# A change to a kernel

A Trainium2 kernel in Tile for eight cores. Each change is traced through the code before it is run; then its result is given, and at the end why.

## The inputs

From the reference program:

~~~python
kernel_name = 'mk_adaln_d1_jaxref_r8_43ea11'
~~~

The reference program's inputs, by name, type and shape, before any split over the cores:

~~~text
L0_attn_x: bfloat16 [4, 512, 256]
L0_attn_wq: bfloat16 [256, 256]
L0_attn_wk: bfloat16 [256, 64]
L0_attn_wv: bfloat16 [256, 64]
L0_attn_wo: bfloat16 [256, 256]
L0_ffn_gate_w: bfloat16 [16, 256]
L0_ffn_expert_up_w: bfloat16 [16, 352, 256]
L0_ffn_expert_down_w: bfloat16 [16, 256, 176]
L0_ffn_shared_up_w: bfloat16 [704, 256]
L0_ffn_shared_down_w: bfloat16 [256, 352]
L0_c: bfloat16 [4, 256]
L0_wmod: bfloat16 [256, 1536]
~~~

## The kernel

This version passes the check below.

~~~python
import contextlib
import math
import ml_dtypes
import numpy as np
import concourse.bass as bass
from concourse import mybir
from concourse.kernels.custom_comms.operand import get_peer_info
from concourse.libnrt import PhysicalAddress, logical_to_physical_core_id
ACT = mybir.ActivationFunctionType
ALU = mybir.AluOpType
AX = mybir.AxisListType
BF = mybir.dt.bfloat16
F32 = mybir.dt.float32
REPEAT = 2
GROUPS = [list(range(8))]
def input_shard_spec():
    return {
        "L0_attn_x": (("core_a", "core_b"), None, None),
        "L0_c": (("core_a", "core_b"), None),
    }
def _tables():
    f = np.arange(64)[None, :]
    p = np.arange(128)[:, None]
    masks = np.stack([2 * f + j >= p for j in range(2)]).astype(np.float32)
    ident = np.eye(128, dtype=np.float32)
    ones8 = np.zeros((128, 4, 32), np.float32)
    for i in range(4):
        ones8[:, i, 8 * i : 8 * i + 8] = 1
    key = np.arange(256)[None, :]
    caps = np.stack([np.where(key <= 2 * p + j, 3.3e38, -3.3e38) for j in range(2)]).astype(np.float32)
    b = ml_dtypes.bfloat16
    return masks.astype(b), ident.astype(b), ones8.reshape(128, 128).astype(b), caps.astype(b)
def kernel(tc, ins, outs):
    nc = tc.nc
    out = outs[0]
    x, c = ins["L0_attn_x"], ins["L0_c"]
    wq, wk, wv, wo = (ins["L0_attn_" + n] for n in ("wq", "wk", "wv", "wo"))
    gate_w, eu, ed = ins["L0_ffn_gate_w"], ins["L0_ffn_expert_up_w"], ins["L0_ffn_expert_down_w"]
    su, sd, wmod = ins["L0_ffn_shared_up_w"], ins["L0_ffn_shared_down_w"], ins["L0_wmod"]
    np_mask, np_id, np_ones8, np_cap = _tables()
    d_mask, d_id = nc.inline_tensor(np_mask, name="t_mask"), nc.inline_tensor(np_id, name="t_id")
    d_ones8 = nc.inline_tensor(np_ones8, name="t_ones")
    d_cap = nc.inline_tensor(np_cap, name="t_cap")
    with (
        tc.sbuf_pool(name="w", bufs=1) as w,
        tc.sbuf_pool(name="st", bufs=4) as st,
        tc.sbuf_pool(name="pp", bufs=8) as pp,
        tc.psum_pool(name="ps", bufs=3) as ps,
        tc.psum_pool(name="pm", bufs=2) as pm,
        contextlib.ExitStack() as es,
    ):
        ET = mybir.EngineType
        es.enter_context(tc.manual_schedule(engines={ET.PE, ET.Activation, ET.DVE, ET.Pool, ET.SP}))
        def S():
            return ps.tile([128, 2, 512], F32, name="s")
        def M(dt=F32):
            return pm.tile([128, 512 if dt == F32 else 1024], dt, name="m")
        xa = w.tile([128, 4, 256], BF, name="xa")
        xv = x[0].rearrange("(k p) d -> p k d", p=128)
        cT = w.tile([128, 2], BF, name="cT")
        wm = w.tile([128, 2, 1536], BF, name="wm")
        wmv = wmod[:, :].rearrange("(k p) n -> p k n", p=128)
        ident = w.tile([128, 128], BF, name="ident")
        ones8 = w.tile([128, 4, 32], BF, name="ones8")
        wqs = w.tile([128, 2, 288], BF, name="wqs")
        nc.vector.memzero(wqs[:, :, 256:288])
        wks = w.tile([128, 2, 64], BF, name="wks")
        wkp = w.tile([128, 2, 8, 32], BF, name="wkp")
        wvs = w.tile([128, 2, 64], BF, name="wvs")
        wos = w.tile([128, 2, 256], BF, name="wos")
        mask = w.tile([128, 64], BF, name="mask")
        cap = w.tile([128, 256], BF, name="cap")
        xo = w.tile([128, 2, 256], BF, name="xo")
        wdn = w.tile([128, 2, 16, 48], BF, name="wdn")
        sdn = w.tile([128, 2, 352], BF, name="sdn")
        gwT = w.tile([128, 2, 16], BF, name="gwT")
        suT = w.tile([128, 2, 704], BF, name="suT")
        euT = w.tile([128, 2, 5632], BF, name="euT")
        edT = w.tile([128, 1, 4096], BF, name="edT")
        nc.sync.dma_start(out=xa[:, 0:2], in_=xv[:, 0:2])
        nc.scalar.dma_start(out=cT[:], in_=c[0].rearrange("(k p) -> p k", p=128))
        nc.gpsimd.dma_start(out=ident[:], in_=d_id[:, :])
        nc.gpsimd.dma_start(out=ones8[:].rearrange("p a b -> p (a b)"), in_=d_ones8[:, :])
        nc.sync.dma_start(out=xa[:, 2:4], in_=xv[:, 2:4])
        nc.scalar.dma_start(out=wm[:, :, 0:512], in_=wmv[:, :, 0:512])
        nc.sync.dma_start(out=wks[:], in_=wk[:, :].rearrange("(k p) n -> p k n", p=128))
        nc.sync.dma_start(out=wqs[:, :, 0:256], in_=wq[:, :].rearrange("(k p) n -> p k n", p=128))
        nc.sync.dma_start(out=wvs[:], in_=wv[:, :].rearrange("(k p) n -> p k n", p=128))
        j = nc.sync.partition_id() % 2
        jpe = nc.tensor.partition_id() % 2
        nc.sync.dma_start(out=mask[:], in_=d_mask[bass.ds(j, 1)].squeeze(0))
        nc.sync.dma_start(out=xo[:], in_=x[0].rearrange("(t p two) d -> two p t d", two=2, p=128)[bass.ds(j, 1)].squeeze(0))
        nc.sync.dma_start(out=wm[:, :, 512:1536], in_=wmv[:, :, 512:1536])
        nc.sync.dma_start(out=wos[:], in_=wo[:, :].rearrange("(k p) n -> p k n", p=128))
        nc.sync.dma_start(out=sdn[:], in_=sd[:, :].rearrange("(k p) n -> p k n", p=128))
        for k in range(2):
            nc.sync.dma_start(out=wdn[:, k], in_=ed[:, k * 128 : (k + 1) * 128, 128:176].rearrange("e p i -> p e i"))
        nc.sync.dma_start(out=cap[:], in_=d_cap[bass.ds(j, 1)].squeeze(0))
        nc.sync.dma_start_transpose(out=gwT[:], in_=gate_w[:, :])
        nc.sync.dma_start_transpose(out=suT[:], in_=su[:, :])
        nc.sync.dma_start_transpose(out=euT[:], in_=eu[:, :, :].flatten_outer_dims())
        nc.sync.dma_start_transpose(out=edT[:], in_=ed[:, :, :].flatten_outer_dims()[:, 0:128])
        warm = w.tile([128, 512], BF, name="warm")
        nc.vector.memzero(warm[:])
        dum = w.tile([128, 2], F32, name="dum")
        nc.scalar.activation(dum[:], warm[:, 0:2], ACT.Exp)
        nc.vector.memzero(wkp[:])
        ebase = w.tile([128, 16], F32, name="ebase")
        mhalf = w.tile([128, 4], F32, name="mhalf")
        onec = w.tile([128, 1], BF, name="onec")
        nc.gpsimd.memset(onec[:], 1.0)
        gs = w.tile([128, 2, 8], F32, name="gs")
        cwb = w.tile([128, 2, 128], BF, name="cwb")
        nc.gpsimd.memset(mhalf[:], -0.5)
        nc.gpsimd.memset(ebase[:], math.e)
        nc.gpsimd.memset(gs[:], -1e30)
        nc.gpsimd.memset(cwb[:], 0.0)
        vpad = w.tile([128, 4, 8, 160], BF, name="vpad")
        nc.vector.memzero(vpad[:, 0:2].rearrange("p k g c -> p (k g c)").bitcast(F32))
        nc.gpsimd.memset(vpad[:, 2:4].rearrange("p k g c -> p (k g c)").bitcast(F32), 0.0)
        pw = M()
        def dummies(n):
            for _ in range(n):
                nc.tensor.matmul(pw[:], lhsT=warm[:, 0:128], rhs=warm[:], start=True, stop=True)
        dummies(14)
        sc = w.tile([128, 2], F32, name="sc")
        nc.scalar.activation(sc[:], cT[:], ACT.Exp, scale=-1.0)
        nc.vector.tensor_scalar_add(sc[:], sc[:], 1.0)
        nc.vector.reciprocal(sc[:], sc[:])
        scb = w.tile([128, 2, 128], BF, name="scb")
        scv = w.tile([128, 2], BF, name="scv")
        nc.vector.tensor_mul(scv[:], sc[:], cT[:])
        mods = w.tile([128, 8], F32, name="mods")
        def mod_mm(m0):
            p = M()
            for a in range(2):
                for dc in range(2):
                    for k in range(2):
                        o = (m0 + a) * 256 + dc * 128
                        nc.tensor.matmul(
                            p[:, 2 * a + dc : 2 * a + dc + 1], lhsT=wm[:, k, o : o + 128], rhs=scv[:, k : k + 1],
                            start=(k == 0), stop=(k == 1),
                        )
            return p
        def mod_evac(dst, p):
            nc.vector.tensor_copy(dst[:, 0:2], p[:, 0:2])
            nc.vector.tensor_scalar_add(dst[:, 2:4], p[:, 2:4], 1.0)
        def ln_stats(src, n):
            stt = st.tile([128, n, 6], F32, name="lnst")
            agg = st.tile([128, n, 2], F32, name="lnag")
            for b in range(n):
                nc.vector.bn_stats(out=stt[:, b], in_=src[:, b])
            for b in range(n):
                nc.vector.bn_aggr(out=agg[:, b], in_=stt[:, b])
            rs = st.tile([128, n], F32, name="lnrs")
            nc.vector.tensor_scalar_add(rs[:], agg[:, :, 1], 1e-5)
            nc.gpsimd.tensor_tensor(rs[:], rs[:], mhalf[:, 0:n], op=ALU.pow)
            return agg, rs
        def ln_norm(dst, src, n, agg, rs):
            for b in range(n):
                nc.vector.tensor_scalar(
                    dst[:, b], src[:, b], agg[:, b, 0:1], rs[:, b : b + 1], op0=ALU.subtract, op1=ALU.mult
                )
        xn = w.tile([128, 4, 256], BF, name="xn")
        hT = w.tile([128, 2, 256, 2], BF, name="hT")
        hflat = hT[:].rearrange("p c f two -> p c (f two)")
        QT = w.tile([128, 2, 2, 4, 128], BF, name="QT")
        KT = w.tile([128, 2, 512], BF, name="KT")
        def h_transpose(hf):
            if hf == 0:
                pt = ps.tile([128, 2, 1024], BF, name="s")
            else:
                pt = M(BF)[:].rearrange("p (c n) -> p c n", c=2)
            for dc in range(2):
                for kb in range(2):
                    nc.tensor.transpose(
                        pt[:, dc, kb * 128 : (kb + 1) * 128],
                        xn[:, 2 * hf + kb, dc * 128 : (dc + 1) * 128], ident[:],
                    )
            return pt
        def h_evac(hf, pt, dc, eng):
            o, i = hflat[:, dc, hf * 256 : (hf + 1) * 256], pt[:, dc, 0:256]
            if eng == "v":
                nc.vector.tensor_scalar(o, i, mods[:, 2 + dc : 3 + dc], mods[:, dc : dc + 1], op0=ALU.mult, op1=ALU.add)
            else:
                nc.scalar.activation(o, i, ACT.Identity, scale=mods[:, 2 + dc : 3 + dc], bias=mods[:, dc : dc + 1])
        def qk_mm(hf, t):
            p = S()
            for k in range(2):
                nc.tensor.matmul(
                    p[0:128, 1, 0:256], lhsT=wkp[:, k, 4 * t : 4 * t + 4].rearrange("p g d -> p (g d)")[:, 0:128],
                    rhs=hflat[:, k, hf * 256 : (hf + 1) * 256], start=(k == 0), stop=(k == 1),
                )
            for i in range(4):
                o = t * 128 + i * 8
                for k in range(2):
                    nc.tensor.matmul(
                        p[0:128, 0, i * 128 : (i + 1) * 128], lhsT=wqs[:, k, o : o + 128],
                        rhs=hT[:, k, hf * 128 : (hf + 1) * 128, bass.ds(jpe, 1)].squeeze(2),
                        start=(k == 0), stop=(k == 1),
                    )
            return p
        def kB_mm():
            p = M()
            for t in range(2):
                for k in range(2):
                    nc.tensor.matmul(
                        p[0:128, t * 256 : (t + 1) * 256],
                        lhsT=wkp[:, k, 4 * t : 4 * t + 4].rearrange("p g d -> p (g d)")[:, 0:128],
                        rhs=hflat[:, k, 256:512], start=(k == 0), stop=(k == 1),
                    )
            return lambda: nc.vector.tensor_copy(KT[0:128, :, 256:512], p[0:128].rearrange("p (t n) -> p t n", t=2))
        def qB_mm(t):
            p = M()
            for i in range(4):
                o = t * 128 + i * 8
                for k in range(2):
                    nc.tensor.matmul(
                        p[0:128, i * 128 : (i + 1) * 128], lhsT=wqs[:, k, o : o + 128],
                        rhs=hT[:, k, 128:256, bass.ds(jpe, 1)].squeeze(2), start=(k == 0), stop=(k == 1),
                    )
            return lambda: nc.vector.tensor_copy(QT[0:128, 1, t].rearrange("p i q -> p (i q)"), p[0:128])
        def k_evac(hf, t, p):
            nc.vector.tensor_copy(KT[0:128, t, hf * 256 : (hf + 1) * 256], p[0:128, 1, 0:256])
        def q_evac(hf, t, p, eng):
            f = nc.vector.tensor_copy if eng == "v" else nc.scalar.copy
            f(QT[0:128, hf, t].rearrange("p i q -> p (i q)"), p[0:128, 0])
        def v_mm(hf):
            pv = M()
            for kb in range(2):
                for k in range(2):
                    nc.tensor.matmul(
                        pv[:, kb * 64 : (kb + 1) * 64],
                        lhsT=hflat[:, k, (2 * hf + kb) * 128 : (2 * hf + kb + 1) * 128], rhs=wvs[:, k],
                        start=(k == 0), stop=(k == 1),
                    )
            return pv
        def v_evac(hf, pv):
            vc = st.tile([128, 16, 8], BF, name="vc")
            nc.vector.tensor_copy(vc[:].rearrange("p a d -> p (a d)"), pv[:, 0:128])
            nc.gpsimd.tensor_copy(
                vpad[:, 2 * hf : 2 * hf + 2].rearrange("p k g (i c) -> p (k g) i c", c=40)[:, :, :, 0:8],
                vc[:].unsqueeze(2).broadcast_to((128, 16, 4, 8)),
            )
        scale = 1.0 / math.sqrt(8)
        yT = w.tile([128, 2, 2, 128], BF, name="yT")
        def scores(hf, t, kb, mid):
            nq = 64 if kb == 2 * hf + 1 else 128
            ss = []
            for rp in range(2):
                s = S()
                ss.append(s)
            for _ in range(REPEAT):
                for r in range(4):
                    nc.tensor.matmul(
                        ss[r // 2][:, r % 2, 0 : 4 * nq], lhsT=KT[32 * r : 32 * r + 32, t, kb * 128 : (kb + 1) * 128],
                        rhs=QT[32 * r : 32 * r + 32, hf, t, :, 128 - nq : 128], start=True, stop=True,
                    )
            res = []
            for rp in range(2):
                P = pp.tile([128, 2, 512], BF, name="P")
                nc.scalar.activation(P[:, :, 0 : 4 * nq], ss[rp][:, :, 0 : 4 * nq], ACT.Exp, scale=scale)
                if kb >= 2 * hf:
                    pd = P[:, :, 0 : 4 * nq].rearrange("p c (h q) -> p c h q", q=nq)[:, :, :, 0:64]
                    nc.vector.tensor_tensor(
                        pd, pd, mask[:].unsqueeze(1).unsqueeze(1).broadcast_to((128, 2, 4, 64)), op=ALU.mult
                    )
                res.append(P)
                if rp == 0 and mid is not None:
                    mid()
            return res
        def pv(hf, t, kb, Ps, nd, first, last):
            nq = 64 if kb == 2 * hf + 1 else 128
            for i in range(4):
                for a in range(2):
                    for r in range(4):
                        lhsT = vpad[:, kb, 4 * t + r, 32 * i : 32 * i + 32] if a == 0 else ones8[:, i]
                        nc.tensor.matmul(
                            nd[32 * r : 32 * r + 32, a * 256 + 128 - nq : a * 256 + 128], lhsT=lhsT,
                            rhs=Ps[r // 2][:, r % 2, i * nq : (i + 1) * nq],
                            start=(first and i == 0 and a == 0), stop=(last and i == 3),
                            tile_position=(0, 32 * r), skip_group_check=True,
                        )
        stray = w.tile([128, 4, 128], BF, name="stray")
        safe = w.tile([1, 1], mybir.dt.int32, name="safe")
        def check_range():
            pk = M()
            for n in range(4):
                nc.tensor.matmul(pk[0:1, 0:128], lhsT=onec[:], rhs=stray[:, n], start=(n == 0), stop=(n == 3))
            cnt = st.tile([1, 1], F32, name="cnt")
            def rest():
                nc.vector.tensor_reduce(cnt[:], pk[0:1, 0:128], axis=AX.X, op=ALU.add)
                nc.vector.tensor_scalar(safe[:], cnt[:], 0.0, None, op0=ALU.is_equal)
            return rest
        def safe_attention():
            yrow = w.tile([128, 256], BF, name="yrow")
            for hf in range(2):
                nk = 256 * (hf + 1)
                for t in range(2):
                    for r in range(4):
                        for i in range(4):
                            s = S()
                            nc.tensor.matmul(
                                s[:, 0, 0:nk], lhsT=QT[32 * r : 32 * r + 32, hf, t, i],
                                rhs=KT[32 * r : 32 * r + 32, t, 0:nk], start=True, stop=True,
                            )
                            sm = st.tile([128, 512], F32, name="f_s")
                            nc.vector.tensor_tensor(sm[:, nk - 256 : nk], s[:, 0, nk - 256 : nk], cap[:], op=ALU.min)
                            if hf:
                                nc.vector.tensor_copy(sm[:, 0:256], s[:, 0, 0:256])
                            mx = st.tile([128, 1], F32, name="f_m")
                            nc.vector.tensor_reduce(mx[:], sm[:, 0:nk], axis=AX.X, op=ALU.max)
                            nc.vector.tensor_scalar(mx[:], mx[:], -scale, None, op0=ALU.mult)
                            pr = st.tile([128, 512], BF, name="f_p")
                            nc.scalar.activation(pr[:, 0:nk], sm[:, 0:nk], ACT.Exp, scale=scale, bias=mx[:])
                            dn = st.tile([128, 1], F32, name="f_d")
                            nc.vector.tensor_reduce(dn[:], pr[:, 0:nk], axis=AX.X, op=ALU.add)
                            nc.vector.reciprocal(dn[:], dn[:])
                            pt = M(BF)
                            for kb in range(nk // 128):
                                nc.tensor.transpose(
                                    pt[:, kb * 128 : (kb + 1) * 128], pr[:, kb * 128 : (kb + 1) * 128], ident[:]
                                )
                            pT = st.tile([128, 512], BF, name="f_pt")
                            nc.vector.tensor_copy(pT[:, 0:nk], pt[:, 0:nk])
                            py = M()
                            for kb in range(nk // 128):
                                nc.tensor.matmul(
                                    py[:, 0:8], lhsT=pT[:, kb * 128 : (kb + 1) * 128], rhs=vpad[:, kb, 4 * t + r, 0:8],
                                    start=(kb == 0), stop=(kb == nk // 128 - 1),
                                )
                            o = 128 * t + 32 * r + 8 * i
                            nc.vector.tensor_scalar(yrow[:, o : o + 8], py[:, 0:8], dn[:], None, op0=ALU.mult)
                pt = M(BF)
                for t in range(2):
                    nc.tensor.transpose(pt[:, t * 128 : (t + 1) * 128], yrow[:, t * 128 : (t + 1) * 128], ident[:])
                nc.vector.tensor_copy(yT[:, :, hf], pt[:, 0:256].rearrange("p (t n) -> p t n", t=2))
        def normalize(hf, t, nd):
            rec = st.tile([128, 128], F32, name="rec")
            nc.vector.reciprocal(rec[:], nd[:, 256:384])
            nc.vector.tensor_mul(yT[:, t, hf], nd[:, 0:128], rec[:])
            clip = st.tile([128, 128], F32, name="clip")
            nc.gpsimd.tensor_scalar(clip[:], rec[:], 1e-25, 1e20, op0=ALU.max, op1=ALU.min)
            nc.gpsimd.tensor_tensor(stray[:, 2 * hf + t], clip[:], rec[:], op=ALU.subtract)
        steps = []
        for hf in range(2):
            for t in range(2):
                kbs = [0, 1] if hf == 0 else [2, 3, 0, 1]
                for n, kb in enumerate(kbs):
                    steps.append((hf, t, kb, n == 0, n == len(kbs) - 1))
        state = {"pend": [], "nd": None}
        def flush_pv(keep):
            while len(state["pend"]) > keep:
                hf, t, kb, first, last, Ps = state["pend"].pop(0)
                if first:
                    state["nd"] = M()
                pv(hf, t, kb, Ps, state["nd"], first, last)
                if last:
                    normalize(hf, t, state["nd"])
        def att_step(n, mid=None):
            hf, t, kb, first, last = steps[n]
            state["pend"].append((hf, t, kb, first, last, scores(hf, t, kb, mid)))
            flush_pv(2)
        mods2 = w.tile([128, 4], F32, name="mods2")
        grow = w.tile([128, 2, 256], F32, name="grow")
        wdT = w.tile([128, 9, 256], BF, name="wdT")
        gtl = w.tile([128, 2, 16, 48], BF, name="gtl")
        utl = w.tile([128, 2, 16, 48], BF, name="utl")
        sel = w.tile([128, 22 * 128], BF, name="sel")
        def prep_mods():
            mod_evac(mods2, mod_mm(3))
        def prep_row(a):
            m = (2, 5)[a]
            pg = M()
            for k in range(2):
                nc.tensor.matmul(
                    pg[:, 0:256], lhsT=scb[:, k], rhs=wm[:, k, m * 256 : (m + 1) * 256], start=(k == 0), stop=(k == 1)
                )
            g = st.tile([128, 256], F32, name="gfl")
            gsg = st.tile([128, 256], F32, name="gsg")
            gab = st.tile([128, 256], F32, name="gab")
            nc.vector.tensor_copy(g[:], pg[:, 0:256])
            nc.vector.tensor_scalar(gsg[:], g[:], 0.0, 2.0, op0=ALU.is_ge, op1=ALU.mult)
            nc.vector.scalar_tensor_tensor(gab[:], g[:], -1.0, g[:], op0=ALU.mult, op1=ALU.max)
            nc.vector.tensor_scalar_max(gab[:], gab[:], 0.25)
            nc.vector.scalar_tensor_tensor(grow[:, a], gsg[:], 1.0, gab[:], op0=ALU.subtract, op1=ALU.mult)
        def prep_down(c0):
            wf = wdn[:].rearrange("p k e i -> p k (e i)")
            n = min(4, 9 - c0)
            pw = M(BF)[:].rearrange("p (c n) -> p c n", n=256)
            for cc in range(c0, c0 + n):
                m = 96 if cc == 8 else 128
                for k in range(2):
                    srcw = wf[:, k, cc * 128 : (cc + 1) * 128] if cc < 6 else sdn[:, k, (cc - 6) * 128 : (cc - 6) * 128 + m]
                    nc.tensor.transpose(pw[0:m, cc - c0, k * 128 : (k + 1) * 128], srcw, ident[:])
            m = 96 if c0 == 8 else 128
            return lambda: nc.vector.tensor_copy(wdT[0:m, c0 : c0 + n], pw[0:m, 0:n])
        def prep_pool():
            nc.gpsimd.tensor_copy(
                sel[:, 0:2048].rearrange("p (e n) -> p e n", n=128), ident[:, 0:16].unsqueeze(2).broadcast_to((128, 16, 128))
            )
            nc.gpsimd.tensor_copy(
                sel[:, 2048:2816].rearrange("p (e n) -> p e n", n=48), ident[:, 0:16].unsqueeze(2).broadcast_to((128, 16, 48))
            )
        def prep_tails():
            euv = euT[:].rearrange("p k (e i) -> p k e i", e=16)
            for k in range(2):
                nc.gpsimd.tensor_copy(gtl[:, k], euv[:, k, :, 128:176])
                nc.gpsimd.tensor_copy(utl[:, k], euv[:, k, :, 304:352])
        gtf, utf = gtl[:].rearrange("p k e i -> p k (e i)"), utl[:].rearrange("p k e i -> p k (e i)")
        x2 = w.tile([128, 2, 256], F32, name="x2")
        xn2 = w.tile([128, 2, 256], BF, name="xn2")
        h2T = w.tile([128, 2, 2, 128], BF, name="h2T")
        cwT = w.tile([128, 2, 128], BF, name="cwT")
        cwB = w.tile([128, 2, 22, 128], BF, name="cwB")
        def post(q):
            po = M()
            for t in range(2):
                nc.tensor.matmul(po[:, 0:256], lhsT=yT[:, t, q], rhs=wos[:, t], start=(t == 0), stop=(t == 1))
            yield
            nc.vector.tensor_mul(x2[:, q], po[:, 0:256], grow[:, 0])
            yield
            nc.vector.tensor_add(x2[:, q], x2[:, q], xo[:, q])
            yield
            stt = st.tile([128, 6], F32, name="lnst2")
            agg = st.tile([128, 2], F32, name="lnag2")
            rs = st.tile([128, 1], F32, name="lnrs2")
            nc.vector.bn_stats(out=stt[:], in_=x2[:, q])
            yield
            nc.vector.bn_aggr(out=agg[:], in_=stt[:])
            yield
            nc.vector.tensor_scalar_add(rs[:], agg[:, 1:2], 1e-5)
            nc.gpsimd.tensor_tensor(rs[:], rs[:], mhalf[:, 0:1], op=ALU.pow)
            yield
            nc.vector.tensor_scalar(xn2[:, q], x2[:, q], agg[:, 0:1], rs[:], op0=ALU.subtract, op1=ALU.mult)
            yield
            pt = M(BF)
            for dc in range(2):
                nc.tensor.transpose(pt[:, dc * 128 : (dc + 1) * 128], xn2[:, q, dc * 128 : (dc + 1) * 128], ident[:])
            yield
            for dc in range(2):
                nc.vector.tensor_scalar(
                    h2T[:, q, dc], pt[:, dc * 128 : (dc + 1) * 128], mods2[:, 2 + dc : 3 + dc], mods2[:, dc : dc + 1],
                    op0=ALU.mult, op1=ALU.add,
                )
            yield
        def gate_a(q):
            pl = M()
            for dc in range(2):
                nc.tensor.matmul(pl[:, 0:16], lhsT=h2T[:, q, dc], rhs=gwT[:, dc], start=(dc == 0), stop=(dc == 1))
            return pl
        def gate_x(q, pl):
            lg = pl[:, 0:16]
            mx = st.tile([128, 1], F32, name="mx")
            nc.vector.tensor_reduce(mx[:], lg, axis=AX.X, op=ALU.max)
            lm = st.tile([128, 16], F32, name="lm")
            nc.vector.tensor_scalar(lm[:], lg, mx[:], None, op0=ALU.subtract)
            ex = st.tile([128, 16], F32, name="ex")
            if q == 0:
                nc.scalar.activation(ex[:], lm[:], ACT.Exp)
            else:
                nc.gpsimd.tensor_tensor(ex[:], ebase[:], lm[:], op=ALU.pow)
            return lm, ex
        def gate_b(q, lm, ex):
            nc.vector.tensor_reduce(gs[:, q, 0:4], lm[:].rearrange("p (g e) -> p g e", g=4), axis=AX.X, op=ALU.max)
            yield
            m8 = st.tile([128, 8], F32, name="m8")
            gr = st.tile([128, 8], F32, name="gr")
            nc.vector.max(m8[:], gs[:, q])
            nc.vector.memset(m8[:, 2:8], 1.0)
            yield
            nc.vector.match_replace(gr[:], m8[:], gs[:, q], 2.0)
            yield
            nc.vector.tensor_scalar(gr[:, 0:4], gr[:, 0:4], 2.0, -1e30, op0=ALU.not_equal, op1=ALU.mult)
            yield
            msk = st.tile([128, 16], F32, name="msk")
            nc.vector.tensor_tensor(
                msk[:].rearrange("p (g e) -> p g e", g=4), gr[:, 0:4].unsqueeze(2).broadcast_to((128, 4, 4)),
                lm[:].rearrange("p (g e) -> p g e", g=4), op=ALU.add,
            )
            yield
            e8 = st.tile([128, 8], F32, name="e8")
            er = st.tile([128, 16], F32, name="er")
            nc.vector.max(e8[:], msk[:])
            nc.vector.memset(e8[:, 4:8], 1.0)
            yield
            nc.vector.match_replace(er[:], e8[:], msk[:], 2.0)
            yield
            sm = st.tile([128, 1], F32, name="sm")
            nc.vector.tensor_reduce(sm[:], ex[:], axis=AX.X, op=ALU.add)
            cw = st.tile([128, 16], F32, name="cw")
            ws = st.tile([128, 1], F32, name="ws")
            nc.vector.scalar_tensor_tensor(cw[:], er[:], 2.0, ex[:], op0=ALU.is_equal, op1=ALU.mult)
            yield
            nc.vector.tensor_reduce(ws[:], cw[:], axis=AX.X, op=ALU.add)
            yield
            nc.vector.scalar_tensor_tensor(ws[:], sm[:], 1e-20, ws[:], op0=ALU.mult, op1=ALU.add)
            yield
            nc.vector.reciprocal(ws[:], ws[:])
            yield
            nc.vector.tensor_scalar(cwb[:, q, 0:16], cw[:], ws[:], None, op0=ALU.mult)
            yield
        def gate_c(q):
            pc = M(BF)
            nc.tensor.transpose(pc[:, 0:128], cwb[:, q], ident[:])
            return lambda: nc.vector.tensor_copy(cwT[:, q], pc[:, 0:128])
        def spread(q, c0):
            n = min(8, 22 - c0)
            pb = S()
            for cc in range(n):
                o = (c0 + cc) * 128
                nc.tensor.matmul(
                    pb[:, cc // 4, (cc % 4) * 128 : (cc % 4 + 1) * 128], lhsT=sel[:, o : o + 128], rhs=cwT[:, q],
                    start=True, stop=True,
                )
            nc.scalar.copy(
                cwB[:, q, c0 : c0 + n].rearrange("p a b -> p (a b)"), pb[:].rearrange("p a b -> p (a b)")[:, 0 : n * 128]
            )
        shared = [(suT, cc * 128, suT, 352 + cc * 128, wdT[: 96 if cc == 2 else 128, 6 + cc], None) for cc in range(3)]
        main = [(euT, e * 352, euT, e * 352 + 176, edT[:, 0, e * 256 : (e + 1) * 256], e) for e in range(16)]
        tail = [(gtf, cc * 128, utf, cc * 128, wdT[:, cc], 16 + cc) for cc in range(6)]
        order = [shared[2]] + shared[0:2] + main + tail
        groups = [order[0:1]] + [order[a : a + 4] for a in range(1, 25, 4)]
        mine = w.tile([128, 2, 256], BF, name="mine")
        avs, late = {}, {}
        def up(q, n):
            g = groups[n]
            m = 96 if len(g) == 1 else 128
            gu = S()
            for b, ch in enumerate(g):
                for a in range(2):
                    for k in range(2):
                        src, o = ch[2 * a], ch[2 * a + 1]
                        po = a * 256 + (b % 2) * 128
                        nc.tensor.matmul(
                            gu[0:m, b // 2, po : po + 128], lhsT=src[:, k, o : o + m], rhs=h2T[:, q, k],
                            start=(k == 0), stop=(k == 1),
                        )
            sg = pp.tile([128, 4, 128], BF, name="sg")
            if (q, n) not in avs:
                avs[q, n] = pp.tile([128, 4, 128], BF, name="av", bufs=14)
            av = avs[q, n]
            nb = len(g)
            hb = (nb + 1) // 2
            wd = min(nb, 2) * 128
            sgv = sg[:].rearrange("p (h b) t -> p h (b t)", h=2)
            avv = av[:].rearrange("p (h b) t -> p h (b t)", h=2)
            nc.scalar.activation(sgv[0:m, 0:hb, 0:wd], gu[0:m, 0:hb, 0:wd], ACT.Silu)
            late[q, n] = lambda: nc.vector.tensor_mul(
                avv[0:m, 0:hb, 0:wd], sgv[0:m, 0:hb, 0:wd], gu[0:m, 0:hb, 256 : 256 + wd]
            )
        def gated(q, n):
            late[q, n]()
        def weigh(q, n, eng):
            g, av = groups[n], avs[q, n]
            rt = [b for b in range(len(g)) if g[b][5] is not None]
            if rt:
                b0, c0 = rt[0], g[rt[0]][5]
                eng.tensor_tensor(
                    av[:, b0 : len(g)], av[:, b0 : len(g)], cwB[:, q, c0 : c0 + len(rt)], op=ALU.mult
                )
        accs = {}
        def down(q, n):
            if q not in accs:
                accs[q] = M()
            g = groups[n]
            m = 96 if len(g) == 1 else 128
            for b, ch in enumerate(g):
                nc.tensor.matmul(
                    accs[q][:, 0:256], lhsT=avs[q, n][0:m, b], rhs=ch[4][0:m],
                    start=(n == 0 and b == 0), stop=(n == 6 and b == 3),
                )
        def finish(q):
            yq = st.tile([128, 256], F32, name="yq")
            nc.vector.tensor_mul(yq[:], accs[q][:, 0:256], grow[:, 1])
            nc.vector.tensor_add(mine[:, q], yq[:], x2[:, q])
        got = [w.tile([128, 8, 256], BF, name=f"got{q}") for q in range(2)]
        def collect(q):
            ov = out[:, :, :].rearrange("b (t p two) d -> t p b two d", two=2, t=2)[q]
            recv = cc.sems[q]
            for arm in tc.SwitchCoreId([mybir.EngineType.Pool], n=128):
                rank = arm.logical % 8
                cores = [
                    PhysicalAddress.from_phys(
                        logical_to_physical_core_id(arm.logical - rank + r, arm.node_id_4), node_id=arm.node_id_4
                    )
                    for r in range(8)
                ]
                if rank:
                    peer = get_peer_info(cores[rank], cores[0])
                    cc.remote_dma(
                        got[q][:, rank], mine[:, q], remote_sem=recv, pid=peer.peer_pid,
                        routing_id=peer.peer_routing_id, dma_engine_mask=peer.peer_dma_mask,
                    )
                else:
                    total = sum(get_peer_info(cores[r], cores[0]).peer_dma_mask.bit_count() for r in range(1, 8))
                    cc.wait_inc(recv, total, acquire=[got[q][:]])
            gv = got[q][:].rearrange("p (b two) d -> p b two d", two=2)
            nc.sync.dma_start(out=ov[:, 0, 0], in_=mine[:, q])
            nc.scalar.dma_start(out=ov[:, 0, 1], in_=gv[:, 0, 1])
            nc.sync.dma_start(out=ov[:, 1:4], in_=gv[:, 1:4])
        def nx(g, n):
            for _ in range(n):
                next(g, None)
        stA = ln_stats(xa[:, 0:2], 2)
        stB = ln_stats(xa[:, 2:4], 2)
        pmod = mod_mm(0)
        nc.gpsimd.tensor_copy(wkp[:, :, :, 0:8], wks[:].rearrange("p k (g d) -> p k g d", d=8))
        ln_norm(xn[:, 0:2], xa[:, 0:2], 2, *stA)
        mod_evac(mods, pmod)
        ptA = h_transpose(0)
        h_evac(0, ptA, 0, "v")
        h_evac(0, ptA, 1, "a")
        ln_norm(xn[:, 2:4], xa[:, 2:4], 2, *stB)
        pA0 = qk_mm(0, 0)
        k_evac(0, 0, pA0)
        q_evac(0, 0, pA0, "a")
        pvA = v_mm(0)
        pA1 = qk_mm(0, 1)
        v_evac(0, pvA)
        ptB = h_transpose(1)
        k_evac(0, 1, pA1)
        q_evac(0, 1, pA1, "v")
        h_evac(1, ptB, 0, "v")
        h_evac(1, ptB, 1, "v")
        nc.gpsimd.tensor_copy(scb[:], scv[:].unsqueeze(2).broadcast_to((128, 2, 128)))
        prep_pool()
        evs = []
        att_step(0, lambda: kB_mm()())
        ev = qB_mm(0)
        att_step(1)
        ev()
        pvB = v_mm(1)
        v_evac(1, pvB)
        att_step(2)
        att_step(3)
        att_step(4)
        att_step(5, lambda: qB_mm(1)())
        att_step(6)
        att_step(7)
        prep_row(0)
        prep_mods()
        att_step(8)
        p0 = post(0)
        nx(p0, 6)
        att_step(9)
        nx(p0, 1)
        prep_tails()
        for q in range(2):
            nc.gpsimd.memset(got[q][:].rearrange("p r d -> p (r d)").bitcast(F32), 0.0)
        att_step(10)
        att_step(11)
        nx(p0, 3)
        s0 = gate_x(0, gate_a(0))
        g0 = gate_b(0, *s0)
        nx(g0, 20)
        flush_pv(0)
        cc = es.enter_context(
            tc.collective(replica_groups=GROUPS, shared_outs=[got[0][:], got[1][:]], sems=2)
        )
        cc.wait_entry_barrier(synchronizes=[got[0][:], got[1][:]])
        gp, dv = nc.gpsimd, nc.vector
        up(0, 0)
        gated(0, 0)
        up(0, 1)
        gate_c(0)()
        p1 = post(1)
        nx(p1, 1)
        up(0, 2)
        nx(p1, 1)
        gated(0, 1)
        nx(p1, 2)
        up(0, 3)
        spread(0, 0)
        gated(0, 2)
        nx(p1, 2)
        weigh(0, 1, gp)
        weigh(0, 2, gp)
        gated(0, 3)
        nx(p1, 1)
        up(0, 4)
        nx(p1, 1)
        spread(0, 8)
        nx(p1, 1)
        gated(0, 4)
        pl = gate_a(1)
        up(0, 5)
        spread(0, 16)
        s1 = gate_x(1, pl)
        g1 = gate_b(1, *s1)
        nx(g1, 2)
        gated(0, 5)
        nx(g1, 2)
        up(0, 6)
        nx(g1, 2)
        ev0 = prep_down(0)
        gated(0, 6)
        nx(g1, 1)
        up(1, 0)
        ev0()
        ev0 = prep_down(4)
        gated(1, 0)
        up(1, 1)
        ev0()
        ev1 = prep_down(8)
        ev1()
        nx(g1, 20)
        gated(1, 1)
        up(1, 2)
        weigh(0, 3, gp)
        weigh(0, 4, gp)
        weigh(0, 5, gp)
        weigh(0, 6, gp)
        gc = gate_c(1)
        gated(1, 2)
        gc()
        up(1, 3)
        spread(1, 0)
        gated(1, 3)
        up(1, 4)
        gated(1, 4)
        spread(1, 8)
        weigh(1, 1, dv)
        weigh(1, 2, dv)
        up(1, 5)
        gated(1, 5)
        spread(1, 16)
        weigh(1, 3, dv)
        up(1, 6)
        weigh(1, 4, dv)
        prep_row(1)
        check_range()()
        gated(1, 6)
        safe_v = nc.values_load(
            safe[:], engines=[ET.PE, ET.Activation, ET.DVE, ET.Pool], min_val=0, max_val=1,
            skip_runtime_bounds_check_because="written as a comparison result, 0 or 1",
        )
        for n in range(7):
            down(0, n)
        finish(0)
        with tc.If(safe_v < 1, preferred_fallthrough_block=False):
            safe_attention()
            for q in range(2):
                nx(post(q), 20)
                nx(gate_b(q, *gate_x(q, gate_a(q))), 20)
                gate_c(q)()
                for c0 in (0, 8, 16):
                    spread(q, c0)
                for n in range(7):
                    up(q, n)
                    gated(q, n)
                    if q == 0 or n < 5:
                        weigh(q, n, dv)
                if q == 0:
                    for n in range(7):
                        down(0, n)
                    finish(0)
        collect(0)
        weigh(1, 5, dv)
        weigh(1, 6, dv)
        for n in range(7):
            down(1, n)
        finish(1)
        collect(1)
        es.close()
~~~

## The check

Each version is built for the chip and then run in the instruction-level simulator with its race detector on. The run must end, and the outputs must be finite and agree with the reference within bounds. A version can fail by a data race, a semaphore race, a deadlock, NaN or inf, wrong values, a read of memory that it has not written, or a refusal by the build. The simulator fills memory that was never written with NaN and refuses most reads of bytes that still belong to an earlier tile. Tile gives a tile its slot at its first write; tiles of one tag take their slots in the order in which the code first writes them, while other ready work may be reordered; a deadlock over slots is found when the kernel is built. The race detector takes semaphore waits and drains, with what follows from them, as order. Queue order serves between TensorE's matmuls and transposes, except in the row-tile case below; on another engine it does not order a compute instruction's write after an earlier compute instruction's read, whatever the distance. It also counts as data races, when nothing orders them, two engines on one PSUM bank and 32-partition quadrant, reads included; two matmuls from different row tiles of one tiling mode into one bank and quadrant; and two Pool instructions in which different Q7 cores both read or both write the same 16 partitions, the cores being counted from each operand's start partition. A wait on an engine's compute instruction covers its earlier compute instructions. Most reads of SBUF or PSUM bytes last written under another tensor's name are refused, padding included.

## Change 1, to the kernel above

~~~diff
--- before.py
+++ after.py
@@ -282,26 +282,30 @@
                             tile_position=(0, 32 * r), skip_group_check=True,
                         )
         stray = w.tile([128, 4, 128], BF, name="stray")
-        safe = w.tile([1, 1], mybir.dt.int32, name="safe")
-        def check_range():
+        safe = w.tile([1, 2], mybir.dt.int32, name="safe")
+        def check_range(hf):
             pk = M()
-            for n in range(4):
-                nc.tensor.matmul(pk[0:1, 0:128], lhsT=onec[:], rhs=stray[:, n], start=(n == 0), stop=(n == 3))
+            for t in range(2):
+                nc.tensor.matmul(pk[0:1, 0:128], lhsT=onec[:], rhs=stray[:, 2 * hf + t], start=(t == 0), stop=(t == 1))
             cnt = st.tile([1, 1], F32, name="cnt")
-            def rest():
-                nc.vector.tensor_reduce(cnt[:], pk[0:1, 0:128], axis=AX.X, op=ALU.add)
-                nc.vector.tensor_scalar(safe[:], cnt[:], 0.0, None, op0=ALU.is_equal)
-            return rest
-        def safe_attention():
-            yrow = w.tile([128, 256], BF, name="yrow")
-            for hf in range(2):
-                nk = 256 * (hf + 1)
-                for t in range(2):
-                    for r in range(4):
-                        for i in range(4):
+            nc.vector.tensor_reduce(cnt[:], pk[0:1, 0:128], axis=AX.X, op=ALU.add)
+            nc.vector.tensor_scalar(safe[:, hf : hf + 1], cnt[:], 0.0, None, op0=ALU.is_equal)
+            return nc.values_load(
+                safe[:, hf : hf + 1], min_val=0, max_val=1,
+                skip_runtime_bounds_check_because="a comparison result, 0 or 1",
+            )
+        yrow = w.tile([128, 2, 128], BF, name="yrow")
+        def safe_attention(hf, ok):
+            nk = 256 * (hf + 1)
+            with tc.If(ok < 1, preferred_fallthrough_block=True):
+                with tc.For_i(0, 4) as i:
+                    qi = st.tile([128, 2, 128], BF, name="f_q")
+                    nc.vector.tensor_copy(qi[:], QT[:, hf, :, bass.ds(i, 1)].squeeze(2))
+                    for t in range(2):
+                        for r in range(4):
                             s = S()
                             nc.tensor.matmul(
-                                s[:, 0, 0:nk], lhsT=QT[32 * r : 32 * r + 32, hf, t, i],
+                                s[:, 0, 0:nk], lhsT=qi[32 * r : 32 * r + 32, t],
                                 rhs=KT[32 * r : 32 * r + 32, t, 0:nk], start=True, stop=True,
                             )
                             sm = st.tile([128, 512], F32, name="f_s")
@@ -310,9 +314,11 @@
                                 nc.vector.tensor_copy(sm[:, 0:256], s[:, 0, 0:256])
                             mx = st.tile([128, 1], F32, name="f_m")
                             nc.vector.tensor_reduce(mx[:], sm[:, 0:nk], axis=AX.X, op=ALU.max)
-                            nc.vector.tensor_scalar(mx[:], mx[:], -scale, None, op0=ALU.mult)
+                            nc.vector.tensor_scalar(sm[:, 0:nk], sm[:, 0:nk], mx[:], scale, op0=ALU.subtract, op1=ALU.mult)
                             pr = st.tile([128, 512], BF, name="f_p")
-                            nc.scalar.activation(pr[:, 0:nk], sm[:, 0:nk], ACT.Exp, scale=scale, bias=mx[:])
+                            nc.gpsimd.tensor_tensor(
+                                pr[:, 0:nk], ebase[:, 0:1].broadcast_to((128, nk)), sm[:, 0:nk], op=ALU.pow
+                            )
                             dn = st.tile([128, 1], F32, name="f_d")
                             nc.vector.tensor_reduce(dn[:], pr[:, 0:nk], axis=AX.X, op=ALU.add)
                             nc.vector.reciprocal(dn[:], dn[:])
@@ -329,11 +335,12 @@
                                     py[:, 0:8], lhsT=pT[:, kb * 128 : (kb + 1) * 128], rhs=vpad[:, kb, 4 * t + r, 0:8],
                                     start=(kb == 0), stop=(kb == nk // 128 - 1),
                                 )
-                            o = 128 * t + 32 * r + 8 * i
-                            nc.vector.tensor_scalar(yrow[:, o : o + 8], py[:, 0:8], dn[:], None, op0=ALU.mult)
+                            nc.vector.tensor_scalar(
+                                yrow[:, t, bass.ds(32 * r + 8 * i, 8)], py[:, 0:8], dn[:], None, op0=ALU.mult
+                            )
                 pt = M(BF)
                 for t in range(2):
-                    nc.tensor.transpose(pt[:, t * 128 : (t + 1) * 128], yrow[:, t * 128 : (t + 1) * 128], ident[:])
+                    nc.tensor.transpose(pt[:, t * 128 : (t + 1) * 128], yrow[:, t], ident[:])
                 nc.vector.tensor_copy(yT[:, :, hf], pt[:, 0:256].rearrange("p (t n) -> p t n", t=2))
         def normalize(hf, t, nd):
             rec = st.tile([128, 128], F32, name="rec")
@@ -638,9 +645,11 @@
         att_step(5, lambda: qB_mm(1)())
         att_step(6)
         att_step(7)
+        ok0 = check_range(0)
         prep_row(0)
         prep_mods()
         att_step(8)
+        safe_attention(0, ok0)
         p0 = post(0)
         nx(p0, 6)
         att_step(9)
@@ -661,41 +670,39 @@
         cc.wait_entry_barrier(synchronizes=[got[0][:], got[1][:]])
         gp, dv = nc.gpsimd, nc.vector
         up(0, 0)
+        ok1 = check_range(1)
         gated(0, 0)
         up(0, 1)
         gate_c(0)()
-        p1 = post(1)
-        nx(p1, 1)
         up(0, 2)
-        nx(p1, 1)
         gated(0, 1)
-        nx(p1, 2)
         up(0, 3)
         spread(0, 0)
         gated(0, 2)
+        safe_attention(1, ok1)
+        p1 = post(1)
         nx(p1, 2)
         weigh(0, 1, gp)
         weigh(0, 2, gp)
         gated(0, 3)
-        nx(p1, 1)
+        nx(p1, 2)
         up(0, 4)
-        nx(p1, 1)
+        nx(p1, 2)
+        gated(0, 4)
         spread(0, 8)
         nx(p1, 1)
-        gated(0, 4)
+        up(0, 5)
+        nx(p1, 2)
+        spread(0, 16)
+        gated(0, 5)
         pl = gate_a(1)
-        up(0, 5)
-        spread(0, 16)
+        up(0, 6)
         s1 = gate_x(1, pl)
         g1 = gate_b(1, *s1)
-        nx(g1, 2)
-        gated(0, 5)
-        nx(g1, 2)
-        up(0, 6)
-        nx(g1, 2)
+        nx(g1, 3)
         ev0 = prep_down(0)
         gated(0, 6)
-        nx(g1, 1)
+        nx(g1, 4)
         up(1, 0)
         ev0()
         ev0 = prep_down(4)
@@ -729,32 +736,10 @@
         up(1, 6)
         weigh(1, 4, dv)
         prep_row(1)
-        check_range()()
         gated(1, 6)
-        safe_v = nc.values_load(
-            safe[:], engines=[ET.PE, ET.Activation, ET.DVE, ET.Pool], min_val=0, max_val=1,
-            skip_runtime_bounds_check_because="written as a comparison result, 0 or 1",
-        )
         for n in range(7):
             down(0, n)
         finish(0)
-        with tc.If(safe_v < 1, preferred_fallthrough_block=False):
-            safe_attention()
-            for q in range(2):
-                nx(post(q), 20)
-                nx(gate_b(q, *gate_x(q, gate_a(q))), 20)
-                gate_c(q)()
-                for c0 in (0, 8, 16):
-                    spread(q, c0)
-                for n in range(7):
-                    up(q, n)
-                    gated(q, n)
-                    if q == 0 or n < 5:
-                        weigh(q, n, dv)
-                if q == 0:
-                    for n in range(7):
-                        down(0, n)
-                    finish(0)
         collect(0)
         weigh(1, 5, dv)
         weigh(1, 6, dv)
~~~

### Trace

1. The hunks, in order.
 - `safe` grows from [1,1] to [1,2] int32. `check_range(hf)` sums two `stray` planes into a `pk` tile of tag `m`, writes column `hf` and calls `values_load` with no `engines` list.
 - `yrow` becomes [128,2,128] BF in pool `w`, made outside the function. `safe_attention(hf, ok)` gains its own `tc.If` and a `For_i(0, 4)` over `i`. A new tag `f_q` is [128,2,128] BF in `st`.
 - The max is subtracted and scaled on VectorE into `sm`; the exponential moves from ScalarE to a GpSimd `pow`.
 - `yrow` is written at `bass.ds(32 * r + 8 * i, 8)` and transposed as `yrow[:, t]`.
 - `check_range(0)` comes after `att_step(7)`, and `safe_attention(0, ok0)` after `att_step(8)`.
 - `check_range(1)` comes after `up(0, 0)`, and `safe_attention(1, ok1)` after `gated(0, 2)`. `post(1)` and `gate_b(1)` are re-spaced.
 - The late load and the large late `If` go away.

2. Is `stray[:, 0:2]` written before `check_range(0)`? `flush_pv(2)` leaves two pending, so after `att_step(n)` steps 0 to n-2 are done. Step 1 (hf 0, t 0, last) is processed after `att_step(3)`, step 3 (hf 0, t 1, last) after `att_step(5)`. Both `normalize` calls precede `check_range(0)`, and each fills a whole 128-column plane. For hf 1, step 7 is processed after `att_step(9)` and step 11 in `flush_pv(0)`, which precedes `up(0, 0)`. All four planes are written before their read.

3. Tag `m` has two slots. At `check_range(0)`, the `nd` of (hf 1, t 0) is live: it was made when step 4 was flushed after `att_step(6)`, and ends when step 7 is flushed after `att_step(9)`. One slot remains for `pk`, `pg`, the `prep_mods` tile, the fallback's `pt` and `py`, and `po`. `pk` is read at once by `tensor_reduce`; `pg` and `p` are evacuated in their own functions. In the fallback `pt` is copied to `pT` before `py` is first written, and `py` is consumed by the `yrow` write before the next `pt`. One free slot serves each trip. The passing code already ran `pg`, `p` and `po` past a live `nd`, so the slots are not in strict rotation. No cycle.

4. Tag `s` has three slots of two banks. At the first `If`, step 8's scores have been read by their `Exp`, so all three can come free. At the second, `up(0, 3)` holds one until `gated(0, 3)`; `spread(0, 0)` is copied out and `gated(0, 2)` has read its tile. Two are left, and the fallback needs one at a time. PSUM is 3·2 + 2 = 8 banks, unchanged.

5. The pending numerator sums: `nd` for (1,0) is only partly accumulated when the first `If` is reached. Does a fallback matmul clear its bits? The Trainium skill's page on PSUM limits the clear to the bank holding the output, across the quadrants written. `s`, `pt` and `py` are in other slots, hence other banks. The sum survives on either path.

6. Engines that read `ok`. The old load named PE, Activation, DVE and Pool; the new one names none. The loop's back edge involves all engines, so SP must enter as well. The printed lines do not show the default; an omitted list is most naturally every engine, which is what a block with a loop needs. Can SP stall everything? Its earlier instructions are input DMAs and transposes that depend on no computation, and its next uses are in `collect`. The load waits only for DVE's `is_equal`, which waits for the PE matmul issued before the load. No cycle.

7. `safe` columns: `ok0` reads bytes 0 to 3 after column 0 is written; `check_range(1)` writes bytes 4 to 7. Neither load touches the other column, and nothing reads an unwritten one.

8. Loop contents. `QT[:, hf, :, bass.ds(i, 1)].squeeze(2)` is [128,2,128], matching `qi`. At i=0 the `yrow` offsets are 0, 32, 64, 96; at i=2, 16, 48, 80, 112; at i=3, 24, 56, 88, 120, ending at 128. Over four trips all 128 columns of both t are covered before the transposes. `qi[32r:32r+32, t]` starts on the same partitions as the `KT` slice. The old offset 128t+32r+8i is preserved.

9. Arithmetic: exp(scale·(s−max)) is unchanged. `ebase` is set to e by a memset; the GpSimd operands are `ebase`, `sm` and `pr`, all SBUF, so the no-PSUM rule holds. Masked entries near −3.3e38 give 0. `mx` at [128,1] is a legal pointer scalar and `scale` an immediate. `cap` was loaded by SP much earlier and is tracked.

10. `yrow` is first written inside a loop inside the first `If` and last read inside the second. Can its slot be a problem? Tag `yrow` has one tile and one buffer, so no other tile waits for it, and each `If` rewrites it fully before reading. The printed lines do not show how the builder treats a tile that starts in a skipped block; this remains a residual risk without a visible failure.

11. Is the branch taken? With ordinary sums `rec` lies within 1e-25 to 1e20, so `clip - rec` is 0, the count is 0 and `safe` is 1. The body, with the loop's semaphore resets, is jumped over. `preferred_fallthrough_block=True` only concerns which block is laid out next.

12. `post(1)` has nine yields. The new calls are 2+2+2+1+2 = 9, all before `gate_a(1)`, so `h2T[:, 1]` is complete. `po` is made and read in the first `nx(p1, 2)`; `pt` is made and read in the last. `post(0)` is created after the first `If`, so it reads the corrected `yT[:, :, 0]`; `post(1)` likewise follows the second.

13. `gate_b(1)` has 13 yields: 3+4, then `nx(g1, 20)` finishes, ahead of `gate_c(1)`. `spread(0, 0)` precedes `weigh(0, 1)` and `weigh(0, 2)`; `spread(0, 8)` and `spread(0, 16)` precede the later weighs. `up(0, 5)` plus `spread(0, 16)` hold two `s` slots. `pl` is freed by `gate_x` before `prep_down(0)` takes its `m` tile.

14. The removed block carried no needed wait: `mine[:, 0]` comes from `finish(0)`, and `collect(0)` reads it by tile name. `got` is still zeroed before the entry barrier. `down(0, n)` follows every gated and weighed tile. The 14 `av` tiles fit `bufs=14`. `f_q` adds 4·512 = 2 KiB.

15. Forecast: no fault is certain. The riskiest new accesses are the conditional loops around a live `nd` and a live `up(0, 3)` tile, with `yrow` starting inside one. One slot at a time suffices (`nc.vector.tensor_copy(pT[:, 0:nk], pt[:, 0:nk])` precedes `py`), and the skipped body leaves the main path's data intact. A pass is expected, with a refusal or slot deadlock at build as the main alternative.

Verdict before the run: it passes the check (chance of passing: 66 in 100).

### Result

The version deadlocked.

~~~text
concourse.bass_interp.DeadlockException: Deadlock detected!
Tile m_779 (needed by I-752, BassTileConditionalBlock from kernel.py::300) is waiting for a slot of tag 'm' (without tag= or offset=, a tile's tag is its name) of pool 'pm' (bufs=2); only 1 of that tag's slots is held (by m_590), but this control-flow block can't start until as many are free as its body uses.
If the tiles on a line above must be live at the same time, raise bufs= for their tag or give some of them another tag.
Core 0, ins I-940, InstMatmult from kernel.py::426 deadlocked waiting for instruction I-938, InstTensorCopy from kernel.py::344 to complete in instruction I-940
Core 0, ins I-940, InstMatmult from kernel.py::426 deadlocked waiting for instruction I-936, InstMatmult from kernel.py::343 to start in instruction I-940
Core 0, ins I-940, InstMatmult from kernel.py::426 deadlocked waiting for instruction I-752, BassTileConditionalBlock from kernel.py::300 to start in instruction I-940
Core 0, ins I-941, InstMatmult from kernel.py::426 deadlocked waiting for instruction I-938, InstTensorCopy from kernel.py::344 to complete in instruction I-941
Core 0, ins I-941, InstMatmult from kernel.py::426 deadlocked waiting for instruction I-936, InstMatmult from kernel.py::343 to start in instruction I-941
Core 0, ins I-941, InstMatmult from kernel.py::426 deadlocked waiting for instruction I-940, InstMatmult from kernel.py::426 to start in instruction I-941
Core 0, ins I-942, InstTensorTensor from kernel.py::428 deadlocked waiting for instruction I-941, InstMatmult from kernel.py::426 to complete in instruction I-942
Core 0, ins I-942, InstTensorTensor from kernel.py::428 deadlocked waiting for instruction I-936, InstMatmult from kernel.py::343 to start in instruction I-942
Core 0, ins I-942, InstTensorTensor from kernel.py::428 deadlocked waiting for instruction I-752, BassTileConditionalBlock from kernel.py::300 to start in instruction I-942
[cut]
~~~

## Trying a fix

The message says that the conditional block needs tile `m_779`, that `m_590` alone holds one of the two `m` slots, and that the block waits until as many are free as its body uses. The body uses both: `pt`, then `py`. `m_590` is likely the `nd` of (hf 1, t 0), first written when step 4 is flushed in `att_step(6)` and last read when step 7 is flushed in `att_step(9)`. `safe_attention(0, ok0)` stands before that call, so the block waits for a release queued behind it. The printed list is cut. A repair can start each block with its tags free. After `att_step(9)` one sum is normalized and the next begins only in `att_step(10)`. The second block has the same slip on `s`: `up(0, 3)` holds `gu` until `gated(0, 3)`, behind the block.

~~~diff
--- before.py
+++ after.py
@@ -650,8 +650,8 @@
         prep_mods()
         att_step(8)
+        att_step(9)
         safe_attention(0, ok0)
         p0 = post(0)
         nx(p0, 6)
-        att_step(9)
         nx(p0, 1)
         prep_tails()
@@ -680,4 +680,5 @@
         spread(0, 0)
         gated(0, 2)
+        gated(0, 3)
         safe_attention(1, ok1)
         p1 = post(1)
@@ -685,5 +686,4 @@
         weigh(0, 1, gp)
         weigh(0, 2, gp)
-        gated(0, 3)
         nx(p1, 2)
         up(0, 4)
~~~

At the first block, steps 8 and 9 are pending with their scores already read into `P`, so two `m` and three `s` slots can come free. At the second, `gated(0, 3)` has read the last `gu`, and `pk` and the `gate_c(0)` tile are consumed. `post(0)` still follows its repair block, and no space is added. What remains open is `yrow`, first written in one conditional loop and used in another, and the loop inside an open collective. A pass is more likely than not. Chance of passing: 71 in 100.

The patched version passed the check.

The run confirms that the order of calls, with both hunks together, clears the check; the patched version was not run on a chip. Neither hunk ran alone, so the `s` deadlock stays unproven. For the check the patch cures the fault and keeps the early blocks. It gives up issuing the first stages of `post(0)` before `att_step(9)`. Between `att_step(5)` and `att_step(6)`, with `check_range(0)`, no `nd` is live either; untested.

## Why change 1 failed

The message states the deciding rule: where no tile that its body uses holds a slot yet, a control-flow block starts only when as many slots of a tag are free as its body uses. In this body `pt` and `py` could have taken turns in the one free slot, and the block still did not start. In the original kernel the `If` came after every `nd` was finished. Of tag `m`, only `accs[0]`, which its body itself uses, was still in play; how the builder counts that tile is not printed.

On a chip. The build stops while the instructions are being ordered, so no program exists and nothing reaches a chip.

The trace in hindsight. Step 3 went wrong. It found the live `nd` and the one free slot, then concluded "One free slot serves each trip". That is reasoning for straight-line code: it never asked what the block needs before it starts. Its comparison with `pg`, `p` and `po` was no evidence, since none of those uses beside a live `nd` was inside a control-flow block. Setting `pt` and `py` beside `bufs=2` would have raised the question.

Step 4 made the same assumption for tag `s`: "the fallback needs one at a time". At `safe_attention(1, ok1)` one of three slots is held, and the body makes eight `s` tiles per trip. That is likely a second deadlock, but no run shows it: the patched version moves `gated(0, 3)` ahead of the block in the same try that moves the first block.

Step 15 named a slot deadlock only as an alternative, and repeated the false premise: "One slot at a time suffices".

Step 10's risk about `yrow` did not come true: the patched version keeps that tile as it was and passes.

Step 13 miscounted: `gate_b` has 12 yields, not 13. The slip is harmless, since `nx(g1, 20)` runs it to its end either way.

To carry over. When a conditional or loop block is moved to a place where a tile of a shared tag that the body does not use is live across it, and no tile that the body does use holds a slot yet, count the slots the whole body uses and require that many free at block entry. That its tiles could take turns in one slot is not enough.
